# A change to a kernel

A Trainium2 kernel in Tile for eight cores. Each change is traced through the code before it is run; then its result is given, and at the end why.

## The inputs

From the reference program:

~~~python
kernel_name = 'mk_seq_preln_d1_jaxref_r4_aba6a8'
~~~

The reference program's inputs, by name, type and shape, before any split over the cores:

~~~text
L0_attn_x: bfloat16 [8, 1024, 256]
L0_attn_gamma: bfloat16 [256]
L0_attn_Wq: bfloat16 [256, 1024]
L0_attn_Wkv: bfloat16 [256, 2048]
L0_attn_W_bilinear: bfloat16 [16, 64, 64]
L0_attn_Wo: bfloat16 [1024, 256]
L0_ffn_ln1_g: bfloat16 [256]
L0_ffn_ln1_b: bfloat16 [256]
L0_ffn_w1: bfloat16 [1024, 256]
L0_ffn_b1: bfloat16 [1024]
L0_ffn_ln2_g: bfloat16 [1024]
L0_ffn_ln2_b: bfloat16 [1024]
L0_ffn_w2: bfloat16 [256, 1024]
L0_ffn_b2: bfloat16 [256]
~~~

## The kernel

This version passes the check below.

~~~python
import numpy as np
import concourse.bass as bass
import concourse.tile as tile
from concourse import mybir
FP32 = mybir.dt.float32
FP16 = mybir.dt.float16
BF16 = mybir.dt.bfloat16
ACT = mybir.ActivationFunctionType
ALU = mybir.AluOpType
AX = mybir.AxisListType
N = 1024
DIM = 256
NT = 8
NP = 8
EPS = 1e-5
def input_shard_spec():
    return {"L0_attn_x": (("core_a", "core_b", "hbm"), None, None)}
def _tables():
    d = 64
    theta = (1.0 / np.float32(10000.0) ** (np.arange(0, d, 2, dtype=np.float32) / np.float32(d))).astype(np.float32)
    fr = np.arange(N, dtype=np.float32)[:, None] * theta[None, :]
    emb = np.concatenate([fr, fr], axis=-1).astype(np.float32)
    c, s = np.cos(emb).T, np.sin(emb).T
    idx = np.arange(64)
    sgn = np.where(idx % 2 == 0, -1.0, 1.0)[:, None]
    cos2 = np.concatenate([c, c], 0)
    sin_signed = np.concatenate([s * sgn] * 2, 0)
    sin_partner = np.concatenate([s[idx ^ 1]] * 2, 0)
    tab = np.stack([cos2, sin_signed, sin_partner], 1).astype(np.float16)
    col = np.where(np.arange(128) % 2 == 0, 1.0, -1.0).astype(np.float32)[:, None]
    return tab, col
def kernel(tc, ins, outs):
    nc = tc.nc
    I = {k[3:]: v[tuple(slice(None) for _ in v.shape)] for k, v in ins.items()}
    out = outs[0]
    tab_np, sgn_np = _tables()
    tab_d = nc.inline_tensor(tab_np, name="rope_tab")
    sgn_d = nc.inline_tensor(sgn_np, name="row_sign")
    eye_d = nc.inline_tensor(np.eye(128, dtype=np.float16), name="eye16")
    from contextlib import ExitStack
    with ExitStack() as st:
        cp = st.enter_context(tc.sbuf_pool(name="const", bufs=1))
        wp = st.enter_context(tc.sbuf_pool(name="work", bufs=2))
        dp = st.enter_context(tc.tile_pool(name="dram", bufs=1, space=bass.MemoryType.DRAM))
        psS = st.enter_context(tc.psum_pool(name="psS", bufs=3))
        psM = st.enter_context(tc.psum_pool(name="psM", bufs=2))
        def mtile(shape, dt=FP32):
            return psM.tile(shape, dt, name="m", tag="m")
        x_sb = cp.tile([128, NT, DIM], BF16, name="x_sb")
        xv = I["attn_x"][0].rearrange("(t p) d -> p t d", p=128)
        nc.sync.dma_start(out=x_sb[:, 0:4], in_=xv[:, 0:4])
        nc.scalar.dma_start(out=x_sb[:, 4:8], in_=xv[:, 4:8])
        wq = cp.tile([128, 2, 1024], BF16, name="wq")
        wkv = cp.tile([128, 2, 2048], BF16, name="wkv")
        nc.sync.dma_start(out=wkv[:], in_=I["attn_Wkv"].rearrange("(c p) n -> p c n", p=128))
        nc.scalar.dma_start(out=wq[:], in_=I["attn_Wq"].rearrange("(c p) n -> p c n", p=128))
        ident = cp.tile([128, 128], FP16, name="ident")
        nc.gpsimd.dma_start(out=ident[:], in_=eye_d[:, :])
        vecs = cp.tile([128, 6, 2], BF16, name="vecs")
        nc.gpsimd.dma_start(out=vecs[:, 0, :], in_=I["attn_gamma"].rearrange("(c p) -> p c", p=128), allow_slow_non_contiguous=True)
        tab = cp.tile([128, 3, 1024], FP16, name="tab")
        nc.gpsimd.dma_start(out=tab[:], in_=tab_d[:, :, :])
        sgn = cp.tile([128, 1], FP32, name="sgn")
        nc.gpsimd.dma_start(out=sgn[:], in_=sgn_d[:, :])
        bd = cp.tile([128, NP, 128], BF16, name="bd")
        bdp = cp.tile([128, NP, 128], BF16, name="bdp")
        nc.gpsimd.memset(bd[:], 0.0)
        nc.gpsimd.memset(bdp[:], 0.0)
        W = I["attn_W_bilinear"]
        for par in range(2):
            o = 64 * par
            wv_ = W[par::2].rearrange("q d e -> d q e")
            nc.sync.dma_start(out=bd[o:o + 64, :, o:o + 64], in_=wv_)
            nc.sync.dma_start(out=bdp[o:o + 64:2, :, o:o + 64], in_=wv_[1::2])
            nc.sync.dma_start(out=bdp[o + 1:o + 64:2, :, o:o + 64], in_=wv_[0::2])
        wo = cp.tile([128, 8, DIM], BF16, name="wo")
        nc.sync.dma_start(out=wo[:], in_=I["attn_Wo"].rearrange("(c p) n -> p c n", p=128))
        nc.gpsimd.dma_start(out=vecs[:, 1, :], in_=I["ffn_ln1_g"].rearrange("(c p) -> p c", p=128), allow_slow_non_contiguous=True)
        nc.gpsimd.dma_start(out=vecs[:, 2, :], in_=I["ffn_ln1_b"].rearrange("(c p) -> p c", p=128), allow_slow_non_contiguous=True)
        hv = cp.tile([128, 3, 8], BF16, name="hv")
        nc.gpsimd.dma_start(out=hv[:, 0, :], in_=I["ffn_b1"].rearrange("(c p) -> p c", p=128), allow_slow_non_contiguous=True)
        nc.gpsimd.dma_start(out=hv[:, 1, :], in_=I["ffn_ln2_g"].rearrange("(c p) -> p c", p=128), allow_slow_non_contiguous=True)
        nc.gpsimd.dma_start(out=hv[:, 2, :], in_=I["ffn_ln2_b"].rearrange("(c p) -> p c", p=128), allow_slow_non_contiguous=True)
        b2bc = cp.tile([128, DIM], BF16, name="b2bc")
        nc.gpsimd.dma_start(out=b2bc[:], in_=I["ffn_b2"].partition_broadcast(128))
        vecf = cp.tile([128, 3, 2], FP32, name="vecf")
        st6 = cp.tile([128, NT, 6], FP32, name="st6")
        mv = cp.tile([128, NT, 2], FP32, name="mv")
        rr = cp.tile([128, NT, 3], FP32, name="rr")
        xnT = cp.tile([128, 2, N], FP16, name="xnT")
        gam = cp.tile([128, 2], FP32, name="gam")
        nc.vector.tensor_copy(out=gam[:], in_=vecs[:, 0, :])
        for t in range(NT):
            nc.vector.bn_stats(out=st6[:, t, :], in_=x_sb[:, t, :])
            nc.vector.bn_aggr(out=mv[:, t, :], in_=st6[:, t, :])
        mhalf = cp.tile([128, NT], FP32, name="mhalf")
        nc.gpsimd.memset(mhalf[:], -0.5)
        def double_rstd(var, r, tmp, n):
            nc.gpsimd.tensor_scalar(out=tmp, in0=var, scalar1=EPS, scalar2=None, op0=ALU.add)
            nc.gpsimd.tensor_tensor(out=tmp, in0=tmp, in1=mhalf[:, 0:n], op=ALU.pow)
            nc.gpsimd.tensor_tensor(out=r, in0=tmp, in1=tmp, op=ALU.mult)
            nc.gpsimd.tensor_tensor(out=r, in0=r, in1=var, op=ALU.mult)
            nc.gpsimd.tensor_scalar(out=r, in0=r, scalar1=EPS, scalar2=None, op0=ALU.add)
            nc.gpsimd.tensor_tensor(out=r, in0=r, in1=mhalf[:, 0:n], op=ALU.pow)
            nc.gpsimd.tensor_tensor(out=r, in0=r, in1=tmp, op=ALU.mult)
        double_rstd(mv[:, :, 1], rr[:, :, 0], rr[:, :, 1], NT)
        with tc.psum_pool(name="psT", bufs=1) if False else ExitStack():
            xh = cp.tile([128, NT, DIM], FP16, name="xh")
            for t in range(NT):
                nc.vector.tensor_scalar(out=xh[:, t, :], in0=x_sb[:, t, :], scalar1=mv[:, t, 0:1],
                                        scalar2=rr[:, t, 0:1], op0=ALU.subtract, op1=ALU.mult)
            for c in range(2):
                pt = mtile([128, N], FP16)
                for t in range(NT):
                    nc.tensor.transpose(out=pt[:, t * 128:(t + 1) * 128], in_=xh[:, t, c * 128:(c + 1) * 128], identity=ident[:])
                if c == 0:
                    nc.vector.tensor_scalar(out=xnT[:, c, :], in0=pt[:], scalar1=gam[:, c:c + 1], scalar2=None, op0=ALU.mult)
                else:
                    nc.scalar.activation(out=xnT[:, c, :], in_=pt[:], func=ACT.Copy, scale=gam[:, c:c + 1])
        for q in range(NP):
            pass
        nc.gpsimd.tensor_scalar(out=bdp[:], in0=bdp[:], scalar1=sgn[:, 0:1], scalar2=None, op0=ALU.mult)
        kt = cp.tile([128, NP, N], FP16, name="kt")
        va = cp.tile([128, NT, 16, 65], FP16, name="va")
        nc.gpsimd.memset(va[:, :, :, 64:65], 1.0)
        qz = [cp.tile([128, 2, 512], FP16, name=f"qz{p}") for p in range(NP)]
        for p in range(NP):
            nc.gpsimd.memset(qz[p][64:128, 0, :], 0.0)
            nc.gpsimd.memset(qz[p][0:64, 1, :], 0.0)
        def proj_kv(p):
            kraw = wp.tile([128, N], FP16, name="kraw")
            for j in range(2):
                ps = mtile([128, 512])
                for c in range(2):
                    nc.tensor.matmul(ps[:], wkv[:, c, p * 128:(p + 1) * 128], xnT[:, c, j * 512:(j + 1) * 512], start=c == 0, stop=c == 1)
                nc.scalar.copy(out=kraw[:, j * 512:(j + 1) * 512], in_=ps[:])
            kc = wp.tile([128, N], FP16, name="kc")
            ks = wp.tile([128, N], FP16, name="ks")
            nc.gpsimd.tensor_tensor(out=kc[:], in0=kraw[:], in1=tab[:, 0, :], op=ALU.mult)
            nc.vector.tensor_tensor(out=ks[:], in0=kraw[:], in1=tab[:, 2, :], op=ALU.mult)
            for j in range(2):
                ps = mtile([128, 512])
                nc.tensor.matmul(ps[:], bd[:, p, :], kc[:, j * 512:(j + 1) * 512], start=True, stop=False)
                nc.tensor.matmul(ps[:], bdp[:, p, :], ks[:, j * 512:(j + 1) * 512], start=False, stop=True)
                nc.scalar.mul(out=kt[:, p, j * 512:(j + 1) * 512], in_=ps[:], mul=0.125)
            for tb in range(2):
                ps = mtile([128, 4, 128])
                for i in range(4):
                    t = tb * 4 + i
                    for c in range(2):
                        nc.tensor.matmul(ps[:, i, :], xnT[:, c, t * 128:(t + 1) * 128],
                                         wkv[:, c, 1024 + p * 128:1024 + (p + 1) * 128], start=c == 0, stop=c == 1)
                nc.scalar.copy(out=va[:, tb * 4:(tb + 1) * 4, 2 * p:2 * p + 2, 0:64],
                               in_=ps[:].rearrange("p i (h d) -> p i h d", h=2))
        def proj_q(p, half):
            o = half * 512
            ps = mtile([128, 512])
            for c in range(2):
                nc.tensor.matmul(ps[:], wq[:, c, p * 128:(p + 1) * 128], xnT[:, c, o:o + 512], start=c == 0, stop=c == 1)
            qraw = wp.tile([128, 512], FP16, name="qraw")
            nc.scalar.copy(out=qraw[:], in_=ps[:])
            qsw = wp.tile([128, 512], FP16, name="qsw")
            nc.sync.dma_start(out=qsw[0:128:2, :], in_=qraw[1:128:2, :])
            nc.sync.dma_start(out=qsw[1:128:2, :], in_=qraw[0:128:2, :])
            qa = wp.tile([128, 512], FP16, name="qa")
            qb = wp.tile([128, 512], FP16, name="qb")
            nc.gpsimd.tensor_tensor(out=qa[:], in0=qraw[:], in1=tab[:, 0, o:o + 512], op=ALU.mult)
            nc.gpsimd.tensor_tensor(out=qb[:], in0=qsw[:], in1=tab[:, 1, o:o + 512], op=ALU.mult)
            for par in range(2):
                s = slice(64 * par, 64 * par + 64)
                nc.vector.tensor_tensor(out=qz[p][s, par, :], in0=qa[s, :], in1=qb[s, :], op=ALU.add)
        def unit(p, t, attn):
            P = wp.tile([128, 2, N], FP16, name="P", bufs=3)
            tl = t % 4
            for par in range(2):
                S = psS.tile([128, N], FP32, name="S", tag="S")
                for j in range(2):
                    nc.tensor.matmul(S[:, j * 512:(j + 1) * 512], qz[p][:, par, tl * 128:(tl + 1) * 128],
                                     kt[:, p, j * 512:(j + 1) * 512], start=True, stop=True)
                nm = wp.tile([128, 1], FP32, name="nm", bufs=6)
                nc.vector.tensor_reduce(out=nm[:], in_=S[:], axis=AX.X, op=ALU.max, negate=True)
                nc.scalar.activation(out=P[:, par, :], in_=S[:], func=ACT.Exp, bias=nm[:, 0:1])
            PT = wp.tile([128, 16, 128], FP16, name="PT", bufs=3)
            nc.sync.dma_start_transpose(out=PT[:], in_=P[:].rearrange("p a n -> p (a n)"))
            O = mtile([128, 2, 65])
            for par in range(2):
                for c in range(8):
                    nc.tensor.matmul(O[:, par, :], PT[:, par * 8 + c, :], va[:, c, 2 * p + par, :], start=c == 0, stop=c == 7)
            rc = wp.tile([128, 2, 1], FP32, name="rc", bufs=4)
            nc.vector.reciprocal(out=rc[:], in_=O[:, :, 64:65])
            nc.vector.tensor_tensor(out=attn[:, p * 128:(p + 1) * 128].rearrange("p (h d) -> p h d", h=2),
                                    in0=O[:, :, 0:64], in1=rc[:].to_broadcast([128, 2, 64]), op=ALU.mult)
        w1q = cp.tile([128, 2, 1024], BF16, name="w1q")
        gp = cp.tile([128, 8, 258], FP16, name="gp")
        b1f = cp.tile([128, 8], FP32, name="b1f")
        g1s = cp.tile([128, 2, 2], FP32, name="g1s")
        dbc = cp.tile([128, DIM], FP32, name="dbc")
        sc = cp.tile([128, 8], FP32, name="sc")
        ones_bf = cp.tile([128, 1], BF16, name="ones_bf")
        nc.gpsimd.memset(ones_bf[:], 1.0)
        def ffn_prep():
            with tc.sbuf_pool(name="prep", bufs=1) as pp:
                w1t = wp.tile([128, 2, 1024], BF16, name="g", tag="g", bufs=1)
                w2t = pp.tile([128, 8, DIM], BF16, name="w2t")
                nc.sync.dma_start_transpose(out=w1t[:], in_=I["ffn_w1"])
                nc.sync.dma_start_transpose(out=w2t[:], in_=I["ffn_w2"])
                ab = pp.tile([128, 2], FP32, name="ab")
                nc.vector.tensor_reduce(out=ab[:, 0:1], in_=w1t[:], axis=AX.XY, op=ALU.add, apply_absolute_value=True)
                nc.vector.tensor_reduce(out=ab[:, 1:2], in_=w2t[:], axis=AX.XY, op=ALU.add, apply_absolute_value=True)
                onesf = pp.tile([128, 128], FP32, name="onesf")
                nc.gpsimd.memset(onesf[:], 1.0)
                pm = mtile([128, 2])
                nc.tensor.matmul(pm[:], onesf[:], ab[:], start=True, stop=True)
                mn = pp.tile([128, 2], FP32, name="mn")
                nc.vector.tensor_scalar(out=mn[:], in0=pm[:], scalar1=1.0 / (1024 * 256), scalar2=EPS, op0=ALU.mult, op1=ALU.max)
                nc.vector.reciprocal(out=sc[:, 0:2], in_=mn[:])
                nc.vector.reciprocal(out=sc[:, 2:4], in_=sc[:, 0:2])
                neg = wp.tile([128, 8 * DIM], BF16, name="gq", tag="gq", bufs=1)
                w2q = pp.tile([128, 8, DIM], BF16, name="w2q")
                for src, dst, k in ((w1t[:].rearrange("p a b -> p (a b)"), w1q[:].rearrange("p a b -> p (a b)"), 0),
                                    (w2t[:].rearrange("p a b -> p (a b)"), w2q[:].rearrange("p a b -> p (a b)"), 1)):
                    nc.vector.tensor_scalar(out=neg[:], in0=src, scalar1=sc[:, k:k + 1], scalar2=-0.5, op0=ALU.mult, op1=ALU.is_lt)
                    nc.vector.tensor_scalar(out=dst, in0=src, scalar1=sc[:, k:k + 1], scalar2=0.5, op0=ALU.mult, op1=ALU.is_gt)
                    nc.vector.tensor_tensor(out=dst, in0=dst, in1=neg[:], op=ALU.subtract)
                nc.gpsimd.tensor_copy(out=b1f[:], in_=hv[:, 0, :])
                nc.gpsimd.tensor_scalar(out=g1s[:, 0, :], in0=vecs[:, 1, :], scalar1=sc[:, 2:3], scalar2=None, op0=ALU.mult)
                nc.gpsimd.tensor_scalar(out=g1s[:, 1, :], in0=vecs[:, 2, :], scalar1=sc[:, 2:3], scalar2=None, op0=ALU.mult)
                g2 = pp.tile([128, 8, DIM], FP16, name="g2m")
                g2f = pp.tile([128, 8, 1], FP32, name="g2f")
                nc.gpsimd.tensor_copy(out=g2f[:, :, 0], in_=hv[:, 1, :])
                for c in range(8):
                    nc.vector.tensor_scalar(out=g2[:, c, :], in0=w2q[:, c, :], scalar1=g2f[:, c, :], scalar2=None, op0=ALU.mult)
                ones16 = pp.tile([128, 128], FP16, name="ones16")
                nc.gpsimd.memset(ones16[:], 1.0 / 1024)
                pc = mtile([128, DIM])
                for c in range(8):
                    nc.tensor.matmul(pc[:], ones16[:], g2[:, c, :], start=c == 0, stop=c == 7)
                csum = pp.tile([128, DIM], FP32, name="csum")
                nc.vector.tensor_copy(out=csum[:], in_=pc[:])
                for c in range(8):
                    nc.vector.tensor_tensor(out=gp[:, c, 0:DIM], in0=g2[:, c, :], in1=csum[:], op=ALU.subtract)
                nc.gpsimd.memset(gp[:, :, DIM:DIM + 2], 1.0)
                bb = pp.tile([128, 8, 128], BF16, name="bb")
                nc.gpsimd.tensor_copy(out=bb[:], in_=hv[:, 2, :].unsqueeze(2).to_broadcast([128, 8, 128]))
                pd = mtile([128, DIM])
                for c in range(8):
                    nc.tensor.matmul(pd[:], bb[:, c, :], w2q[:, c, :], start=c == 0, stop=c == 7)
                nc.vector.scalar_tensor_tensor(out=dbc[:], in0=pd[:], scalar=sc[:, 3:4], in1=b2bc[:], op0=ALU.mult, op1=ALU.add)
        every_d = dp.tile([8, 128, NT, DIM], BF16, name="every")
        obuf = cp.tile([128, NT, DIM], BF16, name="obuf")
        x1d = {}
        hT = {}
        def post_attn(t, attn, hslot, hTt):
            aT = wp.tile([128, 8, 128], FP16, name="aT")
            nc.sync.dma_start_transpose(out=aT[:], in_=attn[:])
            py = mtile([128, DIM])
            for c in range(8):
                nc.tensor.matmul(py[:], aT[:, c, :], wo[:, c, :], start=c == 0, stop=c == 7)
            x1 = wp.tile([128, DIM], FP32, name="x1")
            nc.vector.tensor_tensor(out=x1[:], in0=py[:], in1=x_sb[:, t, :], op=ALU.add)
            s6 = wp.tile([128, 6], FP32, name="s6")
            m2 = wp.tile([128, 2], FP32, name="m2")
            r2 = wp.tile([128, 2], FP32, name="r2")
            nc.vector.bn_stats(out=s6[:], in_=x1[:])
            nc.vector.bn_aggr(out=m2[:], in_=s6[:])
            double_rstd(m2[:, 1:2], r2[:, 0:1], r2[:, 1:2], 1)
            xd = wp.tile([128, DIM], FP32, name="xd", bufs=5)
            nc.gpsimd.tensor_tensor(out=xd[:], in0=x1[:], in1=dbc[:], op=ALU.add)
            x1d[t] = xd
            xh1 = wp.tile([128, DIM], FP16, name="xh1")
            nc.vector.tensor_scalar(out=xh1[:], in0=x1[:], scalar1=m2[:, 0:1], scalar2=r2[:, 0:1], op0=ALU.subtract, op1=ALU.mult)
            pt = mtile([128, 2, 128], FP16)
            for c in range(2):
                nc.tensor.transpose(out=pt[:, c, :], in_=xh1[:, c * 128:(c + 1) * 128], identity=ident[:])
            for c in range(2):
                nc.vector.tensor_scalar(out=hTt[:, c, hslot * 128:(hslot + 1) * 128], in0=pt[:, c, :], scalar1=g1s[:, 0, c:c + 1],
                                        scalar2=g1s[:, 1, c:c + 1], op0=ALU.mult, op1=ALU.add)
        def ffn(tiles, hTt):
            n = 128 * len(tiles)
            g = wp.tile([128, 8, 512], FP16, name="g", tag="g", bufs=1)
            gq = wp.tile([128, 8, 512], BF16, name="gq", tag="gq", bufs=1)
            for hc in range(8):
                ph = mtile([128, 512])
                for c in range(2):
                    nc.tensor.matmul(ph[:, 0:n], w1q[:, c, hc * 128:(hc + 1) * 128], hTt[:, c, 0:n], start=c == 0, stop=c == 1)
                nc.scalar.activation(out=g[:, hc, 0:n], in_=ph[:, 0:n], func=ACT.Gelu, bias=b1f[:, hc:hc + 1])
                nc.gpsimd.tensor_tensor(out=gq[:, hc, 0:n], in0=g[:, hc, 0:n], in1=g[:, hc, 0:n], op=ALU.mult)
            for i, t in enumerate(tiles):
                s = slice(i * 128, (i + 1) * 128)
                po = mtile([128, 258])
                for hc in range(8):
                    nc.tensor.matmul(po[:, 0:257], g[:, hc, s], gp[:, hc, 0:257], start=hc == 0, stop=hc == 7)
                for hc in range(8):
                    nc.tensor.matmul(po[:, 257:258], gq[:, hc, s], ones_bf[:], start=hc == 0, stop=hc == 7)
                q = wp.tile([128, 4], FP32, name="q4")
                nc.vector.tensor_scalar(out=q[:, 0:2], in0=po[:, 256:258], scalar1=1.0 / 1024, scalar2=None, op0=ALU.mult)
                nc.gpsimd.tensor_tensor(out=q[:, 2:3], in0=q[:, 0:1], in1=q[:, 0:1], op=ALU.mult)
                nc.gpsimd.tensor_tensor(out=q[:, 1:2], in0=q[:, 1:2], in1=q[:, 2:3], op=ALU.subtract)
                nc.gpsimd.tensor_scalar(out=q[:, 1:2], in0=q[:, 1:2], scalar1=EPS, scalar2=None, op0=ALU.add)
                nc.gpsimd.tensor_tensor(out=q[:, 1:2], in0=q[:, 1:2], in1=mhalf[:, 0:1], op=ALU.pow)
                nc.gpsimd.tensor_tensor(out=q[:, 3:4], in0=q[:, 1:2], in1=sc[:, 3:4], op=ALU.mult)
                nc.vector.scalar_tensor_tensor(out=obuf[:, t, :], in0=po[:, 0:DIM], scalar=q[:, 3:4], in1=x1d[t][:], op0=ALU.mult, op1=ALU.add)
        attnA = [cp.tile([128, 1024], FP16, name=f"attnA{t}") for t in range(4)]
        for p in range(NP):
            proj_q(p, 0)
            proj_kv(p)
            for t in range(4):
                unit(p, t, attnA[t])
            if p == 2:
                ffn_prep()
        hA = cp.tile([128, 2, 512], FP16, name="hA")
        hB = cp.tile([128, 2, 512], FP16, name="hB")
        for p in range(NP):
            proj_q(p, 1)
        for t in range(4, 8):
            attnB = wp.tile([128, 1024], FP16, name="attnB")
            for p in range(NP):
                unit(p, t, attnB)
            if t == 4:
                for u in range(4):
                    post_attn(u, attnA[u], u, hA)
            if t == 5:
                ffn([0, 1, 2, 3], hA)
            post_attn(t, attnB, t - 4, hB)
        ffn([4, 5, 6, 7], hB)
        groups = [list(range(8))]
        snd = dp.tile([128, NT, DIM], BF16, name="snd")
        with tc.collective(replica_groups=groups, shared_outs=[every_d[:]], sems=1) as cc:
            (recv,) = cc.sems
            inc = cc.remote_dma_broadcast_einops(every_d[:].rearrange("r p t d -> r p (t d)"), obuf[:].rearrange("p t d -> p (t d)"), remote_sem=recv, repeat="R p f -> S R p f")
            cc.wait_inc(recv, inc, acquire=[every_d[:]])
        ov = out.rearrange("b (t p) d -> b p t d", p=128)
        engs = [nc.sync, nc.scalar, nc.sync, nc.scalar, nc.sync, nc.scalar, nc.sync, nc.scalar]
        for r in range(8):
            engs[r].dma_start(out=ov[r], in_=every_d[r])
~~~

## The check

Each version is built for the chip and then run in the instruction-level simulator with its race detector on. The run must end, and the outputs must be finite and agree with the reference within bounds. A version can fail by a data race, a semaphore race, a deadlock, NaN or inf, wrong values, a read of memory that it has not written, or a refusal by the build. The simulator fills memory that was never written with NaN and refuses most reads of bytes that still belong to an earlier tile. Tile gives a tile its slot at its first write; tiles of one tag take their slots in the order in which the code first writes them, while other ready work may be reordered; a deadlock over slots is found when the kernel is built.

## Change 1, to the kernel above

~~~diff
--- before.py
+++ after.py
@@ -26,7 +26,8 @@
     cos2 = np.concatenate([c, c], 0)
     sin_signed = np.concatenate([s * sgn] * 2, 0)
     sin_partner = np.concatenate([s[idx ^ 1]] * 2, 0)
-    tab = np.stack([cos2, sin_signed, sin_partner], 1).astype(np.float16)
+    perm = (np.arange(128)[None, :] * 8 + np.arange(8)[:, None]).reshape(-1)
+    tab = np.stack([cos2, sin_signed, sin_partner], 1)[:, :, perm].astype(np.float16)
     col = np.where(np.arange(128) % 2 == 0, 1.0, -1.0).astype(np.float32)[:, None]
     return tab, col
 def kernel(tc, ins, outs):
@@ -47,7 +48,7 @@
         def mtile(shape, dt=FP32):
             return psM.tile(shape, dt, name="m", tag="m")
         x_sb = cp.tile([128, NT, DIM], BF16, name="x_sb")
-        xv = I["attn_x"][0].rearrange("(t p) d -> p t d", p=128)
+        xv = I["attn_x"][0].rearrange("(p t) d -> p t d", p=128)
         nc.sync.dma_start(out=x_sb[:, 0:4], in_=xv[:, 0:4])
         nc.scalar.dma_start(out=x_sb[:, 4:8], in_=xv[:, 4:8])
         wq = cp.tile([128, 2, 1024], BF16, name="wq")
@@ -127,31 +128,40 @@
         for p in range(NP):
             nc.gpsimd.memset(qz[p][64:128, 0, :], 0.0)
             nc.gpsimd.memset(qz[p][0:64, 1, :], 0.0)
-        def proj_kv(p):
-            kraw = wp.tile([128, N], FP16, name="kraw")
-            for j in range(2):
-                ps = mtile([128, 512])
-                for c in range(2):
-                    nc.tensor.matmul(ps[:], wkv[:, c, p * 128:(p + 1) * 128], xnT[:, c, j * 512:(j + 1) * 512], start=c == 0, stop=c == 1)
-                nc.scalar.copy(out=kraw[:, j * 512:(j + 1) * 512], in_=ps[:])
+        raws = {}
+        def proj_k(p, j):
+            if j == 0:
+                raws[p] = wp.tile([128, N], FP16, name="kraw")
+            kraw = raws[p]
+            ps = mtile([128, 512])
+            for c in range(2):
+                nc.tensor.matmul(ps[:], wkv[:, c, p * 128:(p + 1) * 128], xnT[:, c, j * 512:(j + 1) * 512], start=c == 0, stop=c == 1)
+            nc.scalar.copy(out=kraw[:, j * 512:(j + 1) * 512], in_=ps[:])
+        kcs = {}
+        def rope_k(p):
+            kraw = raws[p]
             kc = wp.tile([128, N], FP16, name="kc")
             ks = wp.tile([128, N], FP16, name="ks")
+            kcs[p] = (kc, ks)
+            e2 = nc.vector if p == 0 else nc.gpsimd
             nc.gpsimd.tensor_tensor(out=kc[:], in0=kraw[:], in1=tab[:, 0, :], op=ALU.mult)
-            nc.vector.tensor_tensor(out=ks[:], in0=kraw[:], in1=tab[:, 2, :], op=ALU.mult)
-            for j in range(2):
-                ps = mtile([128, 512])
-                nc.tensor.matmul(ps[:], bd[:, p, :], kc[:, j * 512:(j + 1) * 512], start=True, stop=False)
-                nc.tensor.matmul(ps[:], bdp[:, p, :], ks[:, j * 512:(j + 1) * 512], start=False, stop=True)
-                nc.scalar.mul(out=kt[:, p, j * 512:(j + 1) * 512], in_=ps[:], mul=0.125)
-            for tb in range(2):
-                ps = mtile([128, 4, 128])
-                for i in range(4):
-                    t = tb * 4 + i
-                    for c in range(2):
-                        nc.tensor.matmul(ps[:, i, :], xnT[:, c, t * 128:(t + 1) * 128],
-                                         wkv[:, c, 1024 + p * 128:1024 + (p + 1) * 128], start=c == 0, stop=c == 1)
-                nc.scalar.copy(out=va[:, tb * 4:(tb + 1) * 4, 2 * p:2 * p + 2, 0:64],
-                               in_=ps[:].rearrange("p i (h d) -> p i h d", h=2))
+            e2.tensor_tensor(out=ks[:], in0=kraw[:], in1=tab[:, 2, :], op=ALU.mult)
+        def bil_k(p, j):
+            kc, ks = kcs[p]
+            ps = mtile([128, 512])
+            nc.tensor.matmul(ps[:], bd[:, p, :], kc[:, j * 512:(j + 1) * 512], start=True, stop=False)
+            nc.tensor.matmul(ps[:], bdp[:, p, :], ks[:, j * 512:(j + 1) * 512], start=False, stop=True)
+            nc.scalar.mul(out=kt[:, p, j * 512:(j + 1) * 512], in_=ps[:], mul=0.125)
+        def proj_v(p, tb):
+            ps = mtile([128, 4, 128])
+            for i in range(4):
+                t = tb * 4 + i
+                for c in range(2):
+                    nc.tensor.matmul(ps[:, i, :], xnT[:, c, t * 128:(t + 1) * 128],
+                                     wkv[:, c, 1024 + p * 128:1024 + (p + 1) * 128], start=c == 0, stop=c == 1)
+            nc.scalar.copy(out=va[:, tb * 4:(tb + 1) * 4, 2 * p:2 * p + 2, 0:64],
+                           in_=ps[:].rearrange("p i (h d) -> p i h d", h=2))
+        qrs = {}
         def proj_q(p, half):
             o = half * 512
             ps = mtile([128, 512])
@@ -160,28 +170,37 @@
             qraw = wp.tile([128, 512], FP16, name="qraw")
             nc.scalar.copy(out=qraw[:], in_=ps[:])
             qsw = wp.tile([128, 512], FP16, name="qsw")
-            nc.sync.dma_start(out=qsw[0:128:2, :], in_=qraw[1:128:2, :])
-            nc.sync.dma_start(out=qsw[1:128:2, :], in_=qraw[0:128:2, :])
+            nc.gpsimd.dma_start(out=qsw[0:128:2, :], in_=qraw[1:128:2, :])
+            nc.gpsimd.dma_start(out=qsw[1:128:2, :], in_=qraw[0:128:2, :])
             qa = wp.tile([128, 512], FP16, name="qa")
             qb = wp.tile([128, 512], FP16, name="qb")
             nc.gpsimd.tensor_tensor(out=qa[:], in0=qraw[:], in1=tab[:, 0, o:o + 512], op=ALU.mult)
             nc.gpsimd.tensor_tensor(out=qb[:], in0=qsw[:], in1=tab[:, 1, o:o + 512], op=ALU.mult)
+            qrs[p, half] = (qa, qb)
+        def rope_q(p, half):
+            qa, qb = qrs[p, half]
             for par in range(2):
                 s = slice(64 * par, 64 * par + 64)
                 nc.vector.tensor_tensor(out=qz[p][s, par, :], in0=qa[s, :], in1=qb[s, :], op=ALU.add)
-        def unit(p, t, attn):
-            P = wp.tile([128, 2, N], FP16, name="P", bufs=3)
+        Pt = {}
+        def unit_a(p, t, par):
+            if par == 0:
+                Pt[p, t] = wp.tile([128, 2, N], FP16, name="P", bufs=4)
+            P = Pt[p, t]
             tl = t % 4
-            for par in range(2):
-                S = psS.tile([128, N], FP32, name="S", tag="S")
-                for j in range(2):
-                    nc.tensor.matmul(S[:, j * 512:(j + 1) * 512], qz[p][:, par, tl * 128:(tl + 1) * 128],
-                                     kt[:, p, j * 512:(j + 1) * 512], start=True, stop=True)
-                nm = wp.tile([128, 1], FP32, name="nm", bufs=6)
-                nc.vector.tensor_reduce(out=nm[:], in_=S[:], axis=AX.X, op=ALU.max, negate=True)
-                nc.scalar.activation(out=P[:, par, :], in_=S[:], func=ACT.Exp, bias=nm[:, 0:1])
-            PT = wp.tile([128, 16, 128], FP16, name="PT", bufs=3)
-            nc.sync.dma_start_transpose(out=PT[:], in_=P[:].rearrange("p a n -> p (a n)"))
+            S = psS.tile([128, N], FP32, name="S", tag="S")
+            for j in range(2):
+                nc.tensor.matmul(S[:, j * 512:(j + 1) * 512], qz[p][:, par, tl * 128:(tl + 1) * 128],
+                                 kt[:, p, j * 512:(j + 1) * 512], start=True, stop=True)
+            nm = wp.tile([128, 1], FP32, name="nm", bufs=6)
+            nc.vector.tensor_reduce(out=nm[:], in_=S[:], axis=AX.X, op=ALU.max, negate=True)
+            nc.scalar.activation(out=P[:, par, :], in_=S[:], func=ACT.Exp, bias=nm[:, 0:1])
+            if par == 1:
+                PT = wp.tile([128, 16, 128], FP16, name="PT", tag="PT", bufs=4)
+                nc.sync.dma_start_transpose(out=PT[:], in_=P[:].rearrange("p a n -> p (a n)"))
+                Pt[p, t] = PT
+        def unit_b(p, t, attn):
+            PT = Pt.pop((p, t))
             O = mtile([128, 2, 65])
             for par in range(2):
                 for c in range(8):
@@ -201,7 +220,7 @@
         def ffn_prep():
             with tc.sbuf_pool(name="prep", bufs=1) as pp:
                 w1t = wp.tile([128, 2, 1024], BF16, name="g", tag="g", bufs=1)
-                w2t = pp.tile([128, 8, DIM], BF16, name="w2t")
+                w2t = wp.tile([128, 8, DIM], BF16, name="w2t", tag="PT", bufs=4)
                 nc.sync.dma_start_transpose(out=w1t[:], in_=I["ffn_w1"])
                 nc.sync.dma_start_transpose(out=w2t[:], in_=I["ffn_w2"])
                 ab = pp.tile([128, 2], FP32, name="ab")
@@ -216,7 +235,7 @@
                 nc.vector.reciprocal(out=sc[:, 0:2], in_=mn[:])
                 nc.vector.reciprocal(out=sc[:, 2:4], in_=sc[:, 0:2])
                 neg = wp.tile([128, 8 * DIM], BF16, name="gq", tag="gq", bufs=1)
-                w2q = pp.tile([128, 8, DIM], BF16, name="w2q")
+                w2q = wp.tile([128, 8, DIM], BF16, name="w2q", tag="PT", bufs=4)
                 for src, dst, k in ((w1t[:].rearrange("p a b -> p (a b)"), w1q[:].rearrange("p a b -> p (a b)"), 0),
                                     (w2t[:].rearrange("p a b -> p (a b)"), w2q[:].rearrange("p a b -> p (a b)"), 1)):
                     nc.vector.tensor_scalar(out=neg[:], in0=src, scalar1=sc[:, k:k + 1], scalar2=-0.5, op0=ALU.mult, op1=ALU.is_lt)
@@ -225,7 +244,7 @@
                 nc.gpsimd.tensor_copy(out=b1f[:], in_=hv[:, 0, :])
                 nc.gpsimd.tensor_scalar(out=g1s[:, 0, :], in0=vecs[:, 1, :], scalar1=sc[:, 2:3], scalar2=None, op0=ALU.mult)
                 nc.gpsimd.tensor_scalar(out=g1s[:, 1, :], in0=vecs[:, 2, :], scalar1=sc[:, 2:3], scalar2=None, op0=ALU.mult)
-                g2 = pp.tile([128, 8, DIM], FP16, name="g2m")
+                g2 = wp.tile([128, 8, DIM], FP16, name="g2m", tag="PT", bufs=4)
                 g2f = pp.tile([128, 8, 1], FP32, name="g2f")
                 nc.gpsimd.tensor_copy(out=g2f[:, :, 0], in_=hv[:, 1, :])
                 for c in range(8):
@@ -275,61 +294,91 @@
             for c in range(2):
                 nc.vector.tensor_scalar(out=hTt[:, c, hslot * 128:(hslot + 1) * 128], in0=pt[:, c, :], scalar1=g1s[:, 0, c:c + 1],
                                         scalar2=g1s[:, 1, c:c + 1], op0=ALU.mult, op1=ALU.add)
-        def ffn(tiles, hTt):
-            n = 128 * len(tiles)
-            g = wp.tile([128, 8, 512], FP16, name="g", tag="g", bufs=1)
-            gq = wp.tile([128, 8, 512], BF16, name="gq", tag="gq", bufs=1)
+        gts = {}
+        def ffn1(key, hc, hTt, n):
+            if hc == 0:
+                gts[key] = wp.tile([128, 8, 512], FP16, name="g", tag="g", bufs=1), wp.tile([128, 8, 512], BF16, name="gq", tag="gq", bufs=1)
+            g, gq = gts[key]
+            ph = mtile([128, 512])
+            for c in range(2):
+                nc.tensor.matmul(ph[:, 0:n], w1q[:, c, hc * 128:(hc + 1) * 128], hTt[:, c, 0:n], start=c == 0, stop=c == 1)
+            nc.scalar.activation(out=g[:, hc, 0:n], in_=ph[:, 0:n], func=ACT.Gelu, bias=b1f[:, hc:hc + 1])
+            nc.gpsimd.tensor_tensor(out=gq[:, hc, 0:n], in0=g[:, hc, 0:n], in1=g[:, hc, 0:n], op=ALU.mult)
+        def ffn2(key, i, t):
+            g, gq = gts[key]
+            s = slice(i * 128, (i + 1) * 128)
+            po = mtile([128, 258])
             for hc in range(8):
-                ph = mtile([128, 512])
-                for c in range(2):
-                    nc.tensor.matmul(ph[:, 0:n], w1q[:, c, hc * 128:(hc + 1) * 128], hTt[:, c, 0:n], start=c == 0, stop=c == 1)
-                nc.scalar.activation(out=g[:, hc, 0:n], in_=ph[:, 0:n], func=ACT.Gelu, bias=b1f[:, hc:hc + 1])
-                nc.gpsimd.tensor_tensor(out=gq[:, hc, 0:n], in0=g[:, hc, 0:n], in1=g[:, hc, 0:n], op=ALU.mult)
-            for i, t in enumerate(tiles):
-                s = slice(i * 128, (i + 1) * 128)
-                po = mtile([128, 258])
-                for hc in range(8):
-                    nc.tensor.matmul(po[:, 0:257], g[:, hc, s], gp[:, hc, 0:257], start=hc == 0, stop=hc == 7)
-                for hc in range(8):
-                    nc.tensor.matmul(po[:, 257:258], gq[:, hc, s], ones_bf[:], start=hc == 0, stop=hc == 7)
-                q = wp.tile([128, 4], FP32, name="q4")
-                nc.vector.tensor_scalar(out=q[:, 0:2], in0=po[:, 256:258], scalar1=1.0 / 1024, scalar2=None, op0=ALU.mult)
-                nc.gpsimd.tensor_tensor(out=q[:, 2:3], in0=q[:, 0:1], in1=q[:, 0:1], op=ALU.mult)
-                nc.gpsimd.tensor_tensor(out=q[:, 1:2], in0=q[:, 1:2], in1=q[:, 2:3], op=ALU.subtract)
-                nc.gpsimd.tensor_scalar(out=q[:, 1:2], in0=q[:, 1:2], scalar1=EPS, scalar2=None, op0=ALU.add)
-                nc.gpsimd.tensor_tensor(out=q[:, 1:2], in0=q[:, 1:2], in1=mhalf[:, 0:1], op=ALU.pow)
-                nc.gpsimd.tensor_tensor(out=q[:, 3:4], in0=q[:, 1:2], in1=sc[:, 3:4], op=ALU.mult)
-                nc.vector.scalar_tensor_tensor(out=obuf[:, t, :], in0=po[:, 0:DIM], scalar=q[:, 3:4], in1=x1d[t][:], op0=ALU.mult, op1=ALU.add)
-        attnA = [cp.tile([128, 1024], FP16, name=f"attnA{t}") for t in range(4)]
-        for p in range(NP):
-            proj_q(p, 0)
-            proj_kv(p)
-            for t in range(4):
-                unit(p, t, attnA[t])
-            if p == 2:
-                ffn_prep()
+                nc.tensor.matmul(po[:, 0:257], g[:, hc, s], gp[:, hc, 0:257], start=hc == 0, stop=hc == 7)
+            for hc in range(8):
+                nc.tensor.matmul(po[:, 257:258], gq[:, hc, s], ones_bf[:], start=hc == 0, stop=hc == 7)
+            q = wp.tile([128, 4], FP32, name="q4")
+            nc.vector.tensor_scalar(out=q[:, 0:2], in0=po[:, 256:258], scalar1=1.0 / 1024, scalar2=None, op0=ALU.mult)
+            nc.gpsimd.tensor_tensor(out=q[:, 2:3], in0=q[:, 0:1], in1=q[:, 0:1], op=ALU.mult)
+            nc.gpsimd.tensor_tensor(out=q[:, 1:2], in0=q[:, 1:2], in1=q[:, 2:3], op=ALU.subtract)
+            nc.gpsimd.tensor_scalar(out=q[:, 1:2], in0=q[:, 1:2], scalar1=EPS, scalar2=None, op0=ALU.add)
+            nc.gpsimd.tensor_tensor(out=q[:, 1:2], in0=q[:, 1:2], in1=mhalf[:, 0:1], op=ALU.pow)
+            nc.gpsimd.tensor_tensor(out=q[:, 3:4], in0=q[:, 1:2], in1=sc[:, 3:4], op=ALU.mult)
+            nc.vector.scalar_tensor_tensor(out=obuf[:, t, :], in0=po[:, 0:DIM], scalar=q[:, 3:4], in1=x1d[t][:], op0=ALU.mult, op1=ALU.add)
+        attn = {t: cp.tile([128, 1024], FP16, name=f"attn{t}") for t in range(6)}
+        attn[6], attn[7] = attn[0], attn[1]
         hA = cp.tile([128, 2, 512], FP16, name="hA")
         hB = cp.tile([128, 2, 512], FP16, name="hB")
+        from functools import partial as F
+        units = [(p, t) for p in range(NP) for t in range(4)] + [(p, t) for t in range(4, 8) for p in range(NP)]
+        fill = {u: [] for u in range(64 + 8)}
         for p in range(NP):
-            proj_q(p, 1)
-        for t in range(4, 8):
-            attnB = wp.tile([128, 1024], FP16, name="attnB")
-            for p in range(NP):
-                unit(p, t, attnB)
-            if t == 4:
-                for u in range(4):
-                    post_attn(u, attnA[u], u, hA)
-            if t == 5:
-                ffn([0, 1, 2, 3], hA)
-            post_attn(t, attnB, t - 4, hB)
-        ffn([4, 5, 6, 7], hB)
+            b = 4 * (p - 1)
+            if p > 0:
+                fill[b] += [F(proj_k, p, 0), F(proj_k, p, 1), F(rope_k, p)]
+                fill[b + 1] += [F(proj_q, p, 0)]
+                fill[b + 1] += [F(proj_v, p, 0)]
+                fill[b + 2] += [F(bil_k, p, 0), F(rope_q, p, 0), F(bil_k, p, 1)]
+                fill[b + 3] += [F(proj_v, p, 1)]
+            fill[b + 9] += [F(proj_q, p, 1)]
+            fill[b + 11] += [F(rope_q, p, 1)]
+        fill[5] += [ffn_prep]
+        for i in range(4):
+            fill[36 + i] += [F(post_attn, i, attn[i], i, hA)]
+        for hc in range(8):
+            fill[42 + hc // 4] += [F(ffn1, 0, hc, hA, 512)]
+        for i in range(4):
+            fill[45 + i] += [F(ffn2, 0, i, i)]
+        fill[45] += [F(post_attn, 4, attn[4], 0, hB)]
+        fill[53] += [F(post_attn, 5, attn[5], 1, hB)]
+        fill[61] += [F(post_attn, 6, attn[6], 2, hB)]
+        proj_k(0, 0)
+        proj_k(0, 1)
+        rope_k(0)
+        proj_q(0, 0)
+        bil_k(0, 0)
+        bil_k(0, 1)
+        rope_q(0, 0)
+        proj_v(0, 0)
+        proj_v(0, 1)
+        LAG = 3
+        for u in range(64 + LAG):
+            if u < 64:
+                p, t = units[u]
+                unit_a(p, t, 0)
+                unit_a(p, t, 1)
+            for f in fill[u]:
+                f()
+            if u >= LAG:
+                p, t = units[u - LAG]
+                unit_b(p, t, attn[t])
+        post_attn(7, attn[7], 3, hB)
+        for hc in range(8):
+            ffn1(1, hc, hB, 512)
+        for i in range(4):
+            ffn2(1, i, 4 + i)
         groups = [list(range(8))]
         snd = dp.tile([128, NT, DIM], BF16, name="snd")
         with tc.collective(replica_groups=groups, shared_outs=[every_d[:]], sems=1) as cc:
             (recv,) = cc.sems
             inc = cc.remote_dma_broadcast_einops(every_d[:].rearrange("r p t d -> r p (t d)"), obuf[:].rearrange("p t d -> p (t d)"), remote_sem=recv, repeat="R p f -> S R p f")
             cc.wait_inc(recv, inc, acquire=[every_d[:]])
-        ov = out.rearrange("b (t p) d -> b p t d", p=128)
+        ov = out.rearrange("b (p t) d -> b p t d", p=128)
         engs = [nc.sync, nc.scalar, nc.sync, nc.scalar, nc.sync, nc.scalar, nc.sync, nc.scalar]
         for r in range(8):
             engs[r].dma_start(out=ov[r], in_=every_d[r])
~~~

### Trace

1. The diff, in order.
 - `_tables`: columns of `tab` are permuted by `perm`.
 - `xv`: view becomes "(p t) d"; `ov` at the end becomes "b (p t) d".
 - `proj_kv` is split into `proj_k`, `rope_k`, `bil_k`, `proj_v`; `raws`, `kcs` carry tiles; `ks` moves to GpSimd for p > 0.
 - `proj_q` is split from `rope_q`; the swap DMAs move to the GpSimd queue.
 - `unit` is split into `unit_a`, `unit_b`; tags `P` and `PT` go from 3 to 4 slots.
 - `ffn_prep`: `w2t`, `w2q`, `g2` move from pool `prep` to `wp`, tag `PT`, bufs 4.
 - `ffn` is split into `ffn1`, `ffn2`; `attn` gets six tiles, 6 and 7 reusing 0 and 1.
 - A `units`/`fill` schedule with `LAG = 3` replaces the loops.

2. Token order. In the new view, slot t, partition p holds token 8p + t. Column t*128 + p of `xnT` is therefore token 8p + t. `perm` built from `arange(128)[None, :] * 8 + arange(8)[:, None]` has entry t*128 + p equal to 8p + t, so column 0 is token 0, column 128 is token 1, column 1023 is token 1023. The output view uses the same map. Keys are only summed over, so their order is free as long as K and V share it, and both come from `xnT`. The values agree.

3. Do the split projections still precede their readers? For p = 1, b = 0: `proj_k` and `rope_k` at u = 0, `proj_q(1,0)` and `proj_v(1,0)` at u = 1, `bil_k` and `rope_q` at u = 2, `proj_v(1,1)` at u = 3; unit (1,0) is u = 4. For p = 7, b = 24: the last is u = 27, unit (7,0) is u = 28. The p = 0 group is issued before the loop. These places hold.

4. Is `qz` overwritten by half 1 too soon? `rope_q(p, 1)` stands at b + 11 = 4p + 7; half 0 of pair p is read in units 4p to 4p + 3. For p = 0: written at u = 7, read last at u = 3. For p = 7: written at 35, half 0 read last at 31, half 1 first at unit 39. The `qa`/`qb` slots: at u = 5 `proj_q(0,1)` and `proj_q(2,0)` are both open, two tiles in two slots; they close at u = 7 and u = 6, and the next `proj_q` is at u = 9. Closed.

5. Attention tiles and the tail. `attn[0]` is rewritten as t = 6 from unit 48; `post_attn(0)` is at u = 36, so the earlier reader comes first. `post_attn(4)` at u = 45 follows `unit_b` of unit 39, which runs at u = 42. `xd` has five slots; tiles 0 to 3 are followed by tile 4 at u = 45, then tile 5 at u = 53, after `ffn2` of tile 0 (u = 45). No fault here.

6. Tag `PT`, four slots, first trips. At iteration u, `unit_a` makes PT(u), then `fill[u]` runs, then `unit_b(u - 3)` reads PT(u - 3).
 - u = 0..2: PT(0), PT(1), PT(2) written, none read.
 - u = 3: PT(3) written, then `unit_b(0)` reads PT(0).
 - u = 4: PT(4) takes the slot of PT(0); `unit_b(1)` reads PT(1).
 - u = 5: PT(5) takes the slot of PT(1). PT(2), PT(3), PT(4), PT(5) now hold all four slots. Plain units therefore hold exactly four in code order.

7. Does `ffn_prep`, at `fill[5] += [ffn_prep]`, find a slot? It runs before `unit_b(2)`. Its first write of `w2t` is `nc.sync.dma_start_transpose(out=w2t[:], in_=I["ffn_w2"])`, the seventh tile of tag `PT`. It must take the slot of PT(2), freed only when the matmuls of `unit_b(2)` have read `PT[:, par * 8 + c, :]`. Those matmuls do not use `w2t`, so the question is whether they can be scheduled ahead of `ffn_prep`.

8. What do the matmuls of `unit_b(2)` need? They write `O = mtile([128, 2, 65])`, tag `m`, two PSUM slots. Tiles of one tag are first written in code order. Before O(2) in that tag come the tiles of `ffn_prep`: `pm`, `pc`, `pd`. The first is written by `nc.tensor.matmul(pm[:], onesf[:], ab[:], ...)`. Its operand `ab[:, 1:2]` is the `tensor_reduce` over `w2t[:]`.

9. Joined: `w2t` waits for the release of PT(2); that release waits for the O(2) matmuls; O(2) may not take its `m` slot before `pm`; `pm` waits for `ab`; `ab` waits for `w2t`. This is a cycle. Could another slot serve? PT(3), PT(4), PT(5) are read by `unit_b(3)` to `unit_b(5)`, whose O tiles come later still. A further slot of tag `m` would not help either, since the order, not the count, holds O(2) behind `pm`.

10. Is the cycle new? Earlier, `w2t` sat in pool `prep` with its own bytes, and `unit` read its PT before returning, so no PT was open at `ffn_prep`. Both parts of the change are needed for the cycle. The other two `PT` tiles, `w2q` and `g2`, ask for still more slots while PT(3) and PT(4) are unread, so the same knot repeats after the first.

11. Remaining places. The GpSimd `ks` multiply reads and writes SBUF only, so the Trainium skill's bar on GpSimd touching PSUM does not apply to it. The swap DMAs on GpSimd are plain copies. `ffn1` makes `g`, `gq` after `w1t`, `neg` of the same tags have had their last readers. None of these ranks above the cycle.

12. Weighing: the slot cycle rests on fixed code order in tags `PT` and `m` and does not depend on timing. The build's scheduling should meet it before anything runs. Forecast: a deadlock over slots.

Verdict before the run: it deadlocks (chance of passing: 4 in 100).

### Result

The version deadlocked.

~~~text
concourse.bass_interp.DeadlockException: Deadlock detected!
Tile w2t_541 (needed by I-543, InstDmaTransposeAnt from kernel.py::225) is waiting for a slot of tag 'PT' of pool 'work' (bufs=4); all of that tag's slots are held by PT_383, PT_408, PT_453, PT_501.
If the tiles on a line above must be live at the same time, raise bufs= for their tag or give some of them another tag.
Core 0, ins I-546, InstTensorReduce from kernel.py::228 deadlocked waiting for instruction I-543, InstDmaTransposeAnt from kernel.py::225 to complete in instruction I-546
Core 0, ins I-550, InstMatmult from kernel.py::232 deadlocked waiting for instruction I-546, InstTensorReduce from kernel.py::228 to complete in instruction I-550
Core 0, ins I-552, InstTensorScalarPtr from kernel.py::234 deadlocked waiting for instruction I-550, InstMatmult from kernel.py::232 to complete in instruction I-552
Core 0, ins I-553, InstReciprocal from kernel.py::235 deadlocked waiting for instruction I-552, InstTensorScalarPtr from kernel.py::234 to complete in instruction I-553
Core 0, ins I-554, InstReciprocal from kernel.py::236 deadlocked waiting for instruction I-553, InstReciprocal from kernel.py::235 to complete in instruction I-554
Core 0, ins I-557, InstTensorScalarPtr from kernel.py::241 deadlocked waiting for instruction I-553, InstReciprocal from kernel.py::235 to complete in instruction I-557
Core 0, ins I-558, InstTensorScalarPtr from kernel.py::242 deadlocked waiting for instruction I-553, InstReciprocal from kernel.py::235 to complete in instruction I-558
Core 0, ins I-559, InstTensorTensor from kernel.py::243 deadlocked waiting for instruction I-558, InstTensorScalarPtr from kernel.py::242 to complete in instruction I-559
Core 0, ins I-559, InstTensorTensor from kernel.py::243 deadlocked waiting for instruction I-557, InstTensorScalarPtr from kernel.py::241 to complete in instruction I-559
Core 0, ins I-560, InstTensorScalarPtr from kernels/tile_own
~~~

## Trying a fix

Step 9 of the trace found this cycle. The message's `w2t_541` is its `w2t`; the holders `PT_383`, `PT_408`, `PT_453`, `PT_501` are PT(2) to PT(5) of step 6; I-543, I-546, I-550 are the transpose, the reduction into `ab`, and the `pm` matmul.

~~~diff
--- before.py
+++ after.py
@@ -338,5 +338,5 @@
             fill[b + 9] += [F(proj_q, p, 1)]
             fill[b + 11] += [F(rope_q, p, 1)]
-        fill[5] += [ffn_prep]
+        fill[0] += [ffn_prep]
         for i in range(4):
             fill[36 + i] += [F(post_attn, i, attn[i], i, hA)]
~~~

At u = 0 only PT(0) is open, so `w2t`, `w2q` and `g2` take the other three slots without waiting for any `unit_b`. Their readers all stand inside `ffn_prep`, so later PT tiles get slots. Tile sizes are unchanged: about 206000 bytes a partition against about 212,800 usable. `dbc`, `w1q` and `gp` are still written before u = 36. The main risk is a fault elsewhere in the new schedule, hidden so far by the deadlock; its places recount cleanly. Chance of passing: 87 in 100.

The patched version passed the check.

The pass confirms that one moved line cures the fault: with `ffn_prep` in `fill[0]`, tag `PT` no longer closes the cycle, and no fault hidden behind it fails the check. The split, `LAG = 3`, the shared tag and the four slots stay. What is given up is the helper's later place among the units. The byte total was counted from the code, not printed by the run, and the patched version was not run on a chip.

## Why change 1 failed

The rule that decides the case is the stated one that tiles of one tag are first written in code order: the reader that frees a slot of tag `PT` may itself stand, in tag `m`, behind tiles that wait for that slot. The message prints the legs up to the matmul into `pm`; the leg through `O` follows from the rule.

On a chip. The build stops while the instructions are being ordered, so no program exists and nothing reaches a chip.

The trace in hindsight. Steps 6 to 9 decided the forecast, and they hold. The message confirms the full tag and the legs from `w2t` to `ab` to `pm`; the leg through `O` rests on the order rule. The pass of the patched version bears out steps 2 to 5 and 11 for the check, since it keeps the token permutation, the split projections, the `attn` reuse and the GpSimd multiply. Step 10's remark that `w2q` and `g2` would knot again was not run, and it overstates `g2`: the last readers of `w2t` stand in the loop that fills `w2q`, before the first write of `g2`, so `g2` could take the slot that `w2t` leaves.

To carry over. When a helper's tiles are moved into a tag that a lagged pipeline already fills, count the tiles open at the exact call site, and check whether the reader that frees the oldest one stands, in another tag, behind tiles of the helper that wait for the moved ones.
